# A change to a kernel

A Trainium2 kernel in Tile. Each change is traced through the code before it is run; then its result is given, and at the end why.

## The inputs

From the reference program:

~~~python
kernel_name = 'mk_adj_resnorm_d4_adj_256_8a2271'
~~~

The reference program's inputs, by name, type and shape:

~~~text
x: float32 [128, 64, 256]
adj: float32 [128, 64, 64]
nodemask: float32 [128, 64]
L0_gnn_W1: float32 [5, 256, 512]
L0_gnn_b1: float32 [5, 512]
L0_gnn_W2: float32 [5, 512, 256]
L0_gnn_b2: float32 [5, 256]
L0_gnn_fusion_w: float32 [5]
L1_gnn_W: float32 [256, 256]
L1_gnn_b: float32 [256]
L2_gnn_W: float32 [256, 256]
L2_gnn_conv_w: float32 [4]
L2_gnn_conv_b: float32 [1]
L3_gnn_weight: float32 [5, 256, 256]
L3_gnn_w_ih: float32 [768, 256]
L3_gnn_w_hh: float32 [768, 256]
L3_gnn_b_ih: float32 [768]
L3_gnn_b_hh: float32 [768]
~~~

## The kernel

This version passes the check below. Parts that the changes do not touch are left out, as marked.

~~~python
from contextlib import ExitStack, nullcontext
import numpy as np
import concourse.bass as bass
import concourse.tile as tile
from concourse import mybir
from concourse._compat import with_exitstack
F32 = mybir.dt.float32
AF = mybir.ActivationFunctionType
ALU = mybir.AluOpType
AX = mybir.AxisListType
PSUM = bass.MemoryType.PSUM
B, N, D, HID, L = 128, 64, 256, 512, 5
NG, NJ = 5, 25
GROUPS = [
    list(range(25)),
    [0, 1, 2, 3, 4, 5, 6, 7, 8],
    [0, 9, 10, 11, 12, 13, 14],
    [6, 7, 8, 12, 13, 14],
    [3, 4, 5, 9, 10, 11],
]
CB = 8
H = CB * N // 2
NCH = B // CB
NP = CB // 2
NE = 15
RUNS = [[(0, 25)], [(0, 9)], [(0, 1), (9, 6)], [(6, 3), (12, 3)], [(3, 3), (9, 3)]]
PER = [5, 14, 16, 21, 21]
TR = max(n * len(g) for n, g in zip(PER, GROUPS))
def kind(g, nb):
    return min(g, 3) + (g > 2 and nb < PER[g])
class Unit:
    def __init__(self, g, first):
        self.g, self.n = g, len(GROUPS[g])
        self.tiles = [(b, min(PER[g], B - b)) for b in range(first, min(B, first + 4 * PER[g]), PER[g])]
        self.rows = [nb * self.n for _, nb in self.tiles]
        self.off = [sum(self.rows[:t]) for t in range(len(self.tiles))]
        self.cols = sum(self.rows)
        self.b0, self.nb = first, sum(nb for _, nb in self.tiles)
        self.same, t = [], 0
        while t < len(self.tiles):
            nb = self.tiles[t][1]
            u = t + sum(m == nb for _, m in self.tiles[t:])
            self.same.append((slice(t, u), nb, nb * self.n, kind(g, nb)))
            t = u
UNITS = [Unit(g, b) for g in (1, 2, 3, 4, 0) for b in range(0, B, 4 * PER[g])]
NU = len(UNITS)
# ... lines 47 to 52 stand in the diff
    tc: tile.TileContext,
    x: bass.AP,
    adj: bass.AP,
# ... lines 56 to 75 left out
):
    nc = tc.nc
    wp = ctx.enter_context(tc.tile_pool(name="wp", bufs=1))
    small = ctx.enter_context(tc.tile_pool(name="small", bufs=4))
    keep = ctx.enter_context(tc.tile_pool(name="keep", bufs=1))
    pg = ctx.enter_context(tc.tile_pool(name="pg", bufs=5, space=PSUM))
    pt = ctx.enter_context(tc.tile_pool(name="pt", bufs=3, space=PSUM))
    dram = ctx.enter_context(tc.tile_pool(name="dram", bufs=1, space=bass.MemoryType.DRAM))
    def const(src, shape, name, eng=None, pool=wp):
        t = pool.tile(shape, F32, name=name)
        (eng or nc.sync).dma_start(t, src)
        return t
# ... lines 88 to 101 stand in the diff
        for p in range(n):
            nc.vector.bn_stats(st[:r, p, :], y[:r, p, :])
            nc.vector.bn_aggr(mv[:r, p, :], st[:r, p, :])
        ve = small.tile([128, NP], F32, name="ve")
        nc.vector.tensor_scalar(ve[:r, :n], mv[:r, :n, 1], EPS_LN, None, op0=ALU.add)
        return mv, ve
    def norm_root(mv, ve, by="v", n=NP, r=128):
        by = (by * n)[:n]
        rs = small.tile([128, NP], F32, name="rs")
        nc.gpsimd.tensor_tensor(rs[:r, :n], ve[:r, :n], mhalf[:r, :n], ALU.pow)
        nb = None
        if "a" in by:
            nb = small.tile([128, NP], F32, name="nb")
            nc.vector.scalar_tensor_tensor(nb[:r, :n], mv[:r, :n, 0], -1.0, rs[:r, :n], op0=ALU.mult, op1=ALU.mult)
        return mv, rs, nb
    def norm_apply(y, mv, rs, nb, by="v", n=NP, r=128):
        by = (by * n)[:n]
        for p in range(n):
            v = y[:r, p, :]
            if by[p] == "a":
                nc.scalar.activation(v, v, AF.Identity, bias=nb[:r, p : p + 1], scale=rs[:r, p : p + 1])
            else:
                e = nc.vector if by[p] == "v" else nc.gpsimd
                e.tensor_scalar(v, v, mv[:r, p, 0:1], rs[:r, p : p + 1], op0=ALU.subtract, op1=ALU.mult)
# ... lines 126 to 136 left out
    mhalf = wp.tile([128, NP], F32, name="mhalf")
# ... lines 138 to 141 left out
    def psum(name):
        return pt.tile([128, 512], F32, tag="pt", name=name)
# ... lines 144 to 149 left out
        aB = keep.tile([128, NP, N], F32, name="aB", bufs=1)
        ac = adj[c * CB : (c + 1) * CB].rearrange("(p two) n m -> two n p m", two=2)
        for two in range(2):
            b = slice(two * N, (two + 1) * N)
            nc.sync.dma_start(Ab[b, :, b], ac[two])
        for two in range(2):
# ... lines 156 to 162 left out
    def load_x(c):
        xt = keep.tile([128, NP, D], F32, name="xt", bufs=5)
        b = c * CB
        for two in range(2):
            for o, m, v in ((0, NJ, xa[b // XP][b % XP : b % XP + CB]), (NJ, N - NJ, xb[b : b + CB])):
                nc.sync.dma_start(
                    xt[two * N + o : two * N + o + m], v.rearrange("(p two) n d -> two n p d", two=2)[two]
                )
        xts[c] = xt
    def halves(x):
        return lambda q, k: x[:, q, k * 128 : (k + 1) * 128]
    def gather(src, m, name, pool=keep, tag="ag", bufs=1):
        a = pool.tile([128, 2, NP * 128], F32, tag=tag, name=name, bufs=bufs)
        for k in range(2):
            p = psum("pa")
            for q in range(NP):
                nc.tensor.matmul(p[:, q * 128 : (q + 1) * 128], src(q, k), m[:, q, :], start=True, stop=True)
            with tc.high_priority():
                nc.scalar.copy(a[:, k, :], p)
        return a
    adjs, xts = {}, {}
# ... lines 184 to 277 stand in the diff
        for g in gens:
            yield from g
    def const_later(src, shape, name):
        return const(src, shape, name, nc.gpsimd)
    ctx.enter_context(tc.manual_schedule(engines={mybir.EngineType.PE}))
    with ExitStack() as c0:
        w0 = c0.enter_context(tc.tile_pool(name="w0", bufs=1))
        work = c0.enter_context(tc.tile_pool(name="work0", bufs=1))
        W1 = w0.tile([128, NG, 2, HID], F32, name="W1")
        W2 = w0.tile([128, NG, 4, D], F32, name="W2")
        F = w0.tile([128, 2, B, NE], F32, name="F")
        later = {}
        loads, A, AG, HG, S2, Z, XO = {}, {}, {}, {}, {}, {}, {}
        def load0(i, after=None):
# ... lines 292 to 298 stand in the diff
            for t, (b0, nb) in enumerate(u.tiles):
                row = 0
# ... lines 301 to 307 stand in the diff
                    qx.dma_start(xg[rows, t, :], x[b, f, :])
            if after == "later":
# ... lines 310 to 314 left out
        def prep(i):
# ... lines 316 to 319 left out
            AT = work.tile([TR, 4, TR], F32, name="AT", bufs=4)
            p = psum0("pT").rearrange("p (t n) -> p t n", t=4)
            scale, last = [], evictions[-1] if evictions else None
            for ts, nb, r, k in u.same:
# ... lines 324 to 333 left out
                deg = small.tile([TR, w], F32, name="deg")
# ... lines 335 to 337 left out
                for ps in parts:
# ... lines 339 to 347 left out
                    for t in range(ps.start, ps.stop):
                        nc.tensor.transpose(p[:r, t, :r], A0[:r, t, :r], ident[:r, :r])
                    d = dinv[:, ps.start - ts.start : ps.stop - ts.start, None]
                    scale.append((AT[:r, ps, :r], p[:r, ps, :r], d.to_broadcast([r, n, r])))
# ... lines 352 to 357 stand in the diff
            AT, xg = A[i]
            ag0 = work.tile([128, 2, 512], F32, name="ag0", bufs=2)
            for ks in ((0, 1),) if not i else ((0,), (1,)):
                ps = [psum0("pa0") for _ in ks]
# ... lines 362 to 375 left out
            hg = (keep if i % 2 else work).tile([128, 4, 512], F32, tag="NI", name="hg", bufs=1)
# ... lines 377 to 463 left out
            t = keep.tile([128, NP, D], F32, tag="xt", name="xo", bufs=5)
# ... lines 465 to 472 left out
        zero = keep.tile([128, 4, 512], F32, tag="NI", name="zero", bufs=1)[:, 0, :]
        nc.vector.memset(zero, 0.0)
        eye0 = w0.tile([TR, 5, NJ], F32, name="eye0")
        block0 = w0.tile([TR, 5, TR], F32, name="block0")
# ... lines 477 to 479 left out
        for _ in range(WARM):
            nc.tensor.matmul(p, zero[:, :128], zero, start=True, stop=True)
        nc.scalar.dma_start(block0[:, 1:2], c_block0[:, 1:2])
        ident = const(c_ident, [128, 128], "ident", nc.scalar)
# ... lines 484 to 487 left out
        b2c = const(b2.rearrange("g (k p) -> p (g k)", p=128), [128, NG * 2], "b2", nc.scalar, w0)
        fw = spread(fusion_w, NG, "fw", w0, nc.scalar)
        def load_first(g):
            nc.sync.dma_start(W1[:, g], w1[g].rearrange("(k p) e -> p k e", p=128))
# ... lines 492 to 497 stand in the diff
                for k in range(2):
                    nc.tensor.matmul(
                        p[:, j, :], wls[l][:, k, j * 128 : (j + 1) * 128], ih[:, q, k, :], start=k == 0, stop=k == 1
# ... lines 501 to 505 left out
        def early_stage(i, place):
            for _ in range(places.count((i - g0, place))):
                next(early)
        def stage(f, i, first=0):
            if first <= i < NU:
# ... lines 511 to 518 stand in the diff
            early_stage(i, 0)
            stage(support, i)
# ... lines 521 to 524 left out
            stage(finish, i - 1, g0)
            early_stage(i, 1)
            if i == -1:
                hidden(0)
# ... lines 529 to 535 stand in the diff
                    later[1]()
# ... lines 537 to 553 stand in the diff
                        f(o)
            if i == 0:
                with tc.issue_after(evictions[-1].ins):
                    nc.vector.memset(F, 0.0)
                with tc.issue_after(evictions[2].ins):
# ... lines 559 to 567 left out
                    gw = w0.tile([128, NG], F32, name="gw")
                    nc.vector.tensor_scalar(gw, fe, fr, None, op0=ALU.mult)
                    gb2 = w0.tile([128, NG, 2], F32, name="gb2")
# ... lines 571 to 578 stand in the diff
                    L1W = const_later(l1w.rearrange("(k p) e -> p k e", p=128), [128, 2, D], "L1W")
                    L2W = const_later(l2wT.rearrange("(k p) e -> p k e", p=128), [128, 2, D], "L2W")
                    bih = const_later(bihT, [128, 6], "bih")
                    bhh = const_later(bhhT, [128, 6], "bhh")
                    mask = const_later(maskT, [128, B // 2], "mask")
                brz = wp.tile([128, 4], F32, name="brz")
            elif i == 4:
                with tc.issue_after(evictions[5].ins):
                    nc.vector.tensor_add(brz, bih[:, 0:4], bhh[:, 0:4])
# ... lines 588 to 606 stand in the diff
                for c in (0, 1):
                    load_x(c)
            elif i == g0 + 3:
                load_adj(1)
        for _ in early:
            pass
    work = ctx.enter_context(tc.tile_pool(name="work", bufs=1, reuse_waits="tile"))
    WHH = work.tile([128, 3, 7, 128], F32, name="WHH")
    V = [work.tile([128, 3, 7, 128], F32, name=f"V{l}") for l in range(L)]
# ... lines 616 to 621 left out
        wv = whhT.rearrange("(k p) (q e) -> k p q e", p=128, q=3)
# ... lines 623 to 646 left out
    def sums(a, name):
        t = work.tile([128, 4, H], F32, tag="T" + name, name="T" + name, bufs=2)
        nc.gpsimd.tensor_sub(t[:, 0:2, :], a[:, :, H:], a[:, 0, :].rearrange("p (s n) -> p s n", s=2))
        nc.gpsimd.tensor_sub(t[:, 2, :], a[:, 1, H:], t[:, 0, :])
        nc.gpsimd.tensor_sub(t[:, 3, :], a[:, 1, :H], t[:, 2, :])
        return t
    class Gates:
# ... lines 654 to 656 left out
        def multiply(self, bank, i):
            for g, side in enumerate(self.sides):
                for m, (w, q, a, t) in enumerate(side):
                    rhs = {
                        1: a[:, 0, :H], 2: a[:, 1, :H], 3: a[:, 1, H:], 4: t[:, 3, :], 5: t[:, 0, :], 6: t[:, 2, :],
                        7: t[:, 1, :],
                    }[i]
                    nc.tensor.matmul(
                        bank[:, g, :], w[:, q, i - 1, :], rhs, start=i in (1, 2, 5) and g == 0 and m == 0,
                        stop=m == len(side) - 1, skip_group_check=True,
                    )
# ... lines 668 to 694 stand in the diff
            self.xt, self.A01 = state.pop(c)
        def transpose(self, src, k, name):
            p = psum(name)
            for q in range(NP):
                nc.tensor.transpose(p[:, q * 128 : (q + 1) * 128], src(q, k), ident)
            return p
        def state_of_layer2(self, k):
            if k:
                self.hT = work.tile([128, 2, NP * 128], F32, tag="hT", name="hT", bufs=3)
            p = self.transpose(lambda q, k: self.xt[:, q, k * 128 : (k + 1) * 128], k, "pT3")
            nc.scalar.copy(self.hT[:, k, :], p)
            if not k:
# ... lines 707 to 712 stand in the diff
                    t.rearrange("p a q n -> p q a n"),
                    self.xt[:, :, j * 128 : (j + 1) * 128].rearrange("p q (a i) -> p q a i", a=NP),
                )
                hb = dram.tile([NP, NP, NP, 32, 32], F32, name="hb2", bufs=2)
# ... lines 717 to 726 stand in the diff
            if self.l:
                h = self.h
# ... lines 729 to 813 stand in the diff
                return
            j, f = part[i]
            for q in range(2):
                v = self.RZ[:, q, j, f]
                nc.scalar.activation(
                    v, self.g.a[:, q, :] if i == 4 else v, AF.Sigmoid, bias=brz[:, 2 * q + j : 2 * q + j + 1]
                )
            nc.scalar.activation(self.keep_n[:, j, f], v, AF.Identity, bias=1.0, scale=-1.0)
            (nc.vector if i == 3 else nc.gpsimd).tensor_mul(v, v, self.hT[:, j, f])
# ... lines 823 to 840 left out
            mv = small.tile([128, NP, 2], F32, name="mv")[:, :2]
# ... lines 842 to 855 left out
            rs = small.tile([128, NP], F32, name="rs")[:, :2]
# ... lines 857 to 862 left out
                nb = small.tile([128, NP], F32, name="nb")[:, :2]
# ... lines 864 to 877 left out
        def output(self):
            for q in range(NP):
                m = self.c * NP + q
                y = self.xt[:, q, :].rearrange("p (j a i) -> p j a i", j=2, a=NP)
# ... lines 882 to 888 stand in the diff
            elif norm:
                mv, rs, _ = norm
                nb = small.tile([128, NP], F32, name="nb")
                nc.vector.scalar_tensor_tensor(nb, mv[:, :, 0], -1.0, rs, op0=ALU.mult, op1=ALU.mult)
                with tc.issue_after(tanhs[-1].ins):
                    norm_apply(self.xt, mv, rs, nb, "a")
            else:
                layernorm(self.xt, "a")
            for h in range(2):
                nc.sync.dma_start(ov[self.c][:, 2 * h : 2 * h + 2], self.xt[:, 2 * h : 2 * h + 2])
    rows = []
    weights = fold()
    for c in (0, 1):
        for _ in range(4):
# ... lines 903 to 907 left out
        next(weights)
        rows[c].messages()
    for _ in weights:
# ... lines 911 to 974 stand in the diff
                for _ in filler:
                    pass
                u = s // L + 2
# ... lines 978 to 1000 stand in the diff
    norms.append(x.last_out(1))
    for half in range(2):
        x.last_store(half, *norms[half])
def _constants():
    ident = np.eye(128, dtype=np.float32)
    block = np.zeros((TR, 5, TR), np.float32)
    eye = np.zeros((TR, 5, NJ), np.float32)
    for g, nb in [(0, PER[0]), (1, PER[1]), (2, PER[2]), (3, PER[3]), (3, B % PER[3])]:
# ... lines 1009 to 1053 left out
~~~

## The check

Each version is built for the chip and then run in the instruction-level simulator with its race detector on. The run must end, and the outputs must be finite and agree with the reference within bounds. A version can fail by a data race, a semaphore race, a deadlock, NaN or inf, wrong values, a read of memory that it has not written, or a refusal by the build. The simulator fills memory that was never written with NaN and refuses most reads of bytes that still belong to an earlier tile. Tile gives a tile its slot at its first write; tiles of one tag take their slots in the order in which the code first writes them, while other ready work may be reordered; a deadlock over slots is found when the kernel is built. The race detector takes semaphore waits and drains, with what follows from them, as order. Queue order serves between TensorE's matmuls and transposes, except in the row-tile case below; on another engine it does not order a compute instruction's write after an earlier compute instruction's read, whatever the distance. It also counts as data races, when nothing orders them, two engines on one PSUM bank and 32-partition quadrant, reads included; two matmuls from different row tiles of one tiling mode into one bank and quadrant; and two Pool instructions in which different Q7 cores both read or both write the same 16 partitions, the cores being counted from each operand's start partition. A wait on an engine's compute instruction covers its earlier compute instructions. Most reads of SBUF or PSUM bytes last written under another tensor's name are refused, padding included.

## Change 1, to the kernel above

~~~diff
--- before.py
+++ after.py
@@ -47,6 +47,29 @@
 XP = 40
 EPS_LN = 1e-5
 WARM = 4
+ORDERS = {
+    "p": """
+u3 u4 R1 r1 t7 p R2 u7 l R5 h f0 f1 e R6 r6 d0 N1 A2 n1 N2 B2 p S2 N6 R7 X2 r7
+n6 T2 p N5 R4 y A7 U2 N7 S7 n7 p S4 R3 B7 A3 N4 S3 X7 d1 N3 B3 X3 X4 G p T4 T3
+""",
+    "8": """
+u4 l R1 R5 R2 t7 u3 f0 u7 e r1 R6 f1 N1 h p n1 p N2 d1 A2 r6 B2 N6 S2 d0 R7 N5
+r7 X2 p n6 A7 R4 N7 p y n7 R3 B7 S4 S7 N4 A3 T2 X7 X4 N3 S3 B3 X3 U2 p T4 G T3
+""",
+    "9": """
+u4 t7 l R1 R5 p R2 r1 u7 A2 u3 f0 h d0 R6 f1 p r6 p N1 d1 n1 N2 S2 B2 X2 R7 N6
+r7 N5 n6 T2 N7 A7 U2 y R4 n7 R3 p S4 S7 e B7 N4 A3 S3 G N3 p X7 X4 B3 X3 p T4
+T3
+""",
+    "0": """
+l u4 t7 u3 R1 u7 R5 f0 R2 r1 R6 f1 N1 A2 h n1 r6 N2 S2 N6 R7 n6 B2 y N5 r7 p X2
+N7 d0 T2 A7 n7 p B7 p e d1 U2 S7 R4 R3 A3 G S4 N4 p S3 N3 B3 X4 X3 T4 X7 T3
+""",
+    "1": """
+u4 p t7 u3 f0 R1 R2 u7 R5 h l r1 f1 R6 r6 N1 N2 e n1 A2 N6 d0 R7 S2 B2 n6 r7 N5
+p A7 N7 X2 n7 d1 T2 y p R4 B7 p R3 S7 A3 U2 S4 N3 B3 N4 S3 G X7 X3 X4 T4 T3 p
+""",
+}
 @with_exitstack
 def gnn_stack(
     ctx: ExitStack,
@@ -88,14 +111,18 @@
     def spread(src, n, name, pool=wp, eng=None):
         return const(bass.AP(tensor=src.tensor, offset=src.offset, ap=[[0, 128], [1, n]]), [128, n], name, eng, pool)
     powers, evictions, relus, tanhs = [], [], [], []
-    def inv_sqrt(v, n, p, name):
+    def inv_sqrt_begin(v, n, p, name):
         s = small.tile([p, n], F32, name=name + "s")
         nc.vector.scalar_tensor_tensor(s, v, 0.0, v, op0=ALU.is_equal, op1=ALU.add)
         r = small.tile([p, n], F32, name=name + "r")
         powers.append(nc.gpsimd.tensor_tensor(r, s, mhalf[:p, :n], ALU.pow))
+        return v, r, n, p, name
+    def inv_sqrt_end(v, r, n, p, name):
         o = small.tile([p, n], F32, name=name + "o")
         nc.vector.scalar_tensor_tensor(o, v, 0.0, r, op0=ALU.not_equal, op1=ALU.mult)
         return o
+    def inv_sqrt(*a):
+        return inv_sqrt_end(*inv_sqrt_begin(*a))
     def norm_stats(y, n=NP, r=128):
         st = small.tile([128, NP, 6], F32, name="st")
         mv = small.tile([128, NP, 2], F32, name="mv")
@@ -184,94 +211,118 @@
     state = {}
     Ab = keep.tile([128, NP, 128], F32, name="Ab")
     AT1 = keep.tile([128, NP, 128], F32, name="AT1")
+    poly0 = keep.tile([128, NP, 128], F32, name="poly0")
     def mid(c, first=False):
         aB = adjs.pop(c)
         A01 = keep.tile([128, NP, 128], F32, name="A01", bufs=4)
-        with tc.issue_after(evictions[-1].ins):
-            for two in range(2):
-                b = slice(two * N, (two + 1) * N)
-                nc.vector.transpose(AT1[b, :, b], aB[b])
-        nc.vector.tensor_scalar(A01, Ab, 0.0, None, op0=ALU.not_equal)
+        with tc.issue_after(evictions[-1].ins) if first else nullcontext():
+            aT = keep.tile([128, NP, N], F32, name="aT", bufs=1)
+            nc.vector.transpose(aT, aB)
+        with tc.issue_after(evictions[-1].ins) if first else nullcontext():
+            nc.vector.tensor_scalar(A01, Ab, 0.0, None, op0=ALU.not_equal)
+        if not first:
+            yield
         rsum = small.tile([128, NP], F32, name="rsum")
-        with tc.issue_after(evictions[-1].ins):
+        with tc.issue_after(evictions[-1].ins) if first else nullcontext():
             nc.vector.tensor_reduce(rsum, Ab, AX.X, ALU.add)
         rdeg = small.tile([128, NP], F32, name="rdeg")
         nc.vector.tensor_scalar(rdeg, rsum, 1.0, None, op0=ALU.add)
+        root = inv_sqrt_begin(rdeg, NP, 128, "d1")
         rinv = small.tile([128, NP], F32, name="rinv")
         nc.vector.tensor_scalar(rinv, rsum, 1e-9, None, op0=ALU.add)
         nc.vector.reciprocal(rinv, rinv)
         nc.vector.tensor_scalar(rsum, rsum, 1e-9, None, op0=ALU.add)
-        dg = keep.tile([128, NP, 128], F32, name="dg", bufs=1)
+        if not first:
+            yield
+        dg = keep.tile([128, NP, N], F32, name="dg", bufs=1)
         nc.vector.tensor_mul(
-            dg, ident[:, None, :].to_broadcast([128, NP, 128]), rsum[:, :, None].to_broadcast([128, NP, 128])
+            dg, eyec[:, None, :].to_broadcast([128, NP, N]), rsum[:, :, None].to_broadcast([128, NP, N])
         )
+        poly = keep.tile([128, NP, N], F32, tag="poly", name="poly3", bufs=2)
+        nc.scalar.activation(poly, dg, AF.Identity, scale=cw[:, 2:3])
         An = keep.tile([128, NP, 128], F32, name="An", bufs=1)
         nc.vector.tensor_mul(An, Ab, rinv[:, :, None].to_broadcast([128, NP, 128]))
         yield
-        poly = keep.tile([128, NP, 128], F32, tag="poly", name="poly3", bufs=2)
-        nc.scalar.activation(poly, dg, AF.Identity, scale=cw[:, 2:3])
-        dinv1 = inv_sqrt(rdeg, NP, 128, "d1")
+        dinv1 = inv_sqrt_end(*root)
         with tc.high_priority():
-            nc.vector.scalar_tensor_tensor(poly, AT1, cw[:, 3:4], poly, op0=ALU.mult, op1=ALU.add)
-        nc.vector.tensor_add(AT1, AT1, ident[:, None, :].to_broadcast([128, NP, 128]))
+            nc.vector.scalar_tensor_tensor(poly, aT, cw[:, 3:4], poly, op0=ALU.mult, op1=ALU.add)
+        if not first:
+            yield
+        nc.vector.tensor_add(aT, aT, eyec[:, None, :].to_broadcast([128, NP, N]))
         for two in range(2):
             b = slice(two * N, (two + 1) * N)
-            nc.vector.tensor_mul(AT1[b, :, b], AT1[b, :, b], dinv1[b, :, None].to_broadcast([N, NP, N]))
+            nc.vector.tensor_mul(AT1[b, :, b], aT[b], dinv1[b, :, None].to_broadcast([N, NP, N]))
         yield
-        xt = xts.pop(c)
-        p = psum("pp").rearrange("p (q n) -> p q n", q=NP)
-        for q in range(NP):
-            nc.tensor.matmul(p[:, q, :], An[:, q, :], poly[:, q, :], start=True, stop=True)
-        poly = keep.tile([128, NP, 128], F32, tag="poly", name="poly1", bufs=2)
-        with tc.high_priority():
-            nc.vector.scalar_tensor_tensor(poly, dg, cw[:, 1:2], p, op0=ALU.mult, op1=ALU.add)
-        ag = gather(halves(xt), AT1, "ag1")
-        if not first:
-            yield
-        nc.vector.tensor_add(xt, xt, l1bs[:, None, :].to_broadcast([128, NP, D]))
-        p = psum("pp").rearrange("p (q n) -> p q n", q=NP)
-        for q in range(NP):
-            nc.tensor.matmul(p[:, q, :], An[:, q, :], poly[:, q, :], start=True, stop=True)
-        poly = keep.tile([128, NP, 128], F32, tag="poly", name="poly0", bufs=2)
-        with tc.high_priority():
-            nc.vector.scalar_tensor_tensor(poly, dg, cw[:, 0:1], p, op0=ALU.mult, op1=ALU.add)
-        yield
-        for u in range(NP // 2):
+        def power(poly, k):
+            p = psum("pp")[:, : NP * N].rearrange("p (q n) -> p q n", q=NP)
+            for q in range(NP):
+                nc.tensor.matmul(p[:, q, :], An[:, q, :], poly[:, q, :], start=True, stop=True)
+            if k:
+                poly = keep.tile([128, NP, N], F32, tag="poly", name=f"poly{k}", bufs=2)
+                with tc.high_priority():
+                    nc.vector.scalar_tensor_tensor(poly, dg, cw[:, k : k + 1], p, op0=ALU.mult, op1=ALU.add)
+                return poly
+            for two in range(2):
+                b = slice(two * N, (two + 1) * N)
+                with tc.high_priority():
+                    nc.vector.scalar_tensor_tensor(
+                        poly0[b, :, b], dg[b], cw[b, 0:1], p[b], op0=ALU.mult, op1=ALU.add
+                    )
+            return poly0
+        def product(u, W):
             p = psum("pd").rearrange("p (q d) -> p q d", q=2)
             for h in range(2):
                 q = 2 * u + h
                 for k in range(2):
                     nc.tensor.matmul(
-                        p[:, h, :], ag[:, k, q * 128 : (q + 1) * 128], L1W[:, k, :], start=k == 0, stop=k == 1
+                        p[:, h, :], ag[:, k, q * 128 : (q + 1) * 128], W[:, k, :], start=k == 0, stop=k == 1
                     )
+            return p
+        xt = xts.pop(c)
+        poly = power(poly, 1)
+        if not first:
+            yield
+        ag = gather(halves(xt), AT1, "ag1")
+        if not first:
+            yield
+        nc.vector.tensor_add(xt, xt, l1bs[:, None, :].to_broadcast([128, NP, D]))
+        if not first:
+            yield
+        poly = power(poly, 0)
+        yield
+        for u in range(NP // 2):
+            p = product(u, L1W)
             for h in range(2):
                 q = 2 * u + h
                 nc.vector.scalar_tensor_tensor(
                     xt[:, q, :], p[:, h, :], dinv1[:, q : q + 1], xt[:, q, :], op0=ALU.mult, op1=ALU.add
                 )
+            if not first:
+                yield
         norm = norm_stats(xt)
+        norm = norm_root(*norm)
         yield
-        norm_apply(xt, *norm_root(*norm))
+        norm_apply(xt, *norm)
         yield
         ag = gather(halves(xt), poly, "ag2")
         yield
         for u in range(NP // 2):
-            p = psum("pd").rearrange("p (q d) -> p q d", q=2)
-            for h in range(2):
-                q = 2 * u + h
-                for k in range(2):
-                    nc.tensor.matmul(
-                        p[:, h, :], ag[:, k, q * 128 : (q + 1) * 128], L2W[:, k, :], start=k == 0, stop=k == 1
-                    )
+            p = product(u, L2W)
             v = keep.tile([128, 2, D], F32, name="v", bufs=1)
             for h in range(2):
                 q = 2 * u + h
-                nc.scalar.activation(v[:, h, :], p[:, h, :], AF.Identity, bias=cb, scale=rinv[:, q : q + 1])
-            nc.vector.scalar_tensor_tensor(v, v, 0.2, v, op0=ALU.mult, op1=ALU.max)
+                nc.scalar.activation(
+                    v[:, h, :], p[:, h, :], AF.Prelu, bias=cb, scale=rinv[:, q : q + 1], alpha=0.2
+                )
+            if not first:
+                yield
             nc.vector.tensor_add(xt[:, 2 * u : 2 * u + 2, :], v, xt[:, 2 * u : 2 * u + 2, :])
+        if not first:
+            yield
         norm = norm_stats(xt)
+        norm = norm_root(*norm)
         yield
-        norm_apply(xt, *norm_root(*norm))
+        norm_apply(xt, *norm)
         state[c] = (xt, A01)
         yield
     def both(*gens):
@@ -292,7 +343,7 @@
             u = UNITS[i]
             qa = {0: [nc.sync, nc.scalar, nc.gpsimd, nc.sync], 1: [nc.sync, nc.scalar]}.get(i, [nc.sync])
             qx = nc.gpsimd if i < 3 else nc.sync
-            a = work.tile([TR, 4, NJ], F32, name="a", bufs=3)
+            a = work.tile([TR, 4, NJ], F32, name="a", bufs=3) if u.g == 1 else None
             xg = work.tile([TR, 4, D], F32, name="xg", bufs=6)
             w = u.n if u.g < 2 else NE
             runs = []
@@ -301,7 +352,7 @@
                 for f, m in RUNS[u.g]:
                     runs.append((slice(row, row + nb * m), t, slice(b0, b0 + nb), slice(f, f + m)))
                     row += nb * m
-            for rows, t, b, f in runs:
+            for rows, t, b, f in runs if u.g == 1 else ():
                 qa[t % len(qa)].dma_start(a[rows, t, :w], adj[b, f, 0:w])
             def nodes():
                 for rows, t, b, f in runs:
@@ -352,6 +403,75 @@
             for v in scale:
                 with tc.high_priority():
                     evictions.append(nc.vector.tensor_mul(*v))
+            A[i] = AT, xg
+        def norm_all():
+            nc.vector.tensor_add(AL, AL, eye1[:, None, :].to_broadcast([128, 32, 32]))
+            deg, s, r = (AU.rearrange("p b n -> p (b n)")[:, 128 * v : 128 * v + 128] for v in range(3))
+            all_deg, deg = deg, deg.rearrange("p (g b) -> p g b", g=4)
+            seg = AU[:, 16:20, :].rearrange("p b n -> p (b n)").rearrange("p (b s) -> p b s", s=4)
+            nc.vector.tensor_reduce(seg, AL[:, :, 3:15].rearrange("p b (s m) -> p b s m", m=3), AX.X, ALU.add)
+            nc.vector.tensor_add(deg[:, 2, :], seg[:, :, 1], seg[:, :, 3])
+            nc.vector.tensor_add(deg[:, 3, :], seg[:, :, 0], seg[:, :, 2])
+            nc.vector.tensor_add(deg[:, 1, :], seg[:, :, 2], seg[:, :, 3])
+            nc.vector.tensor_add(deg[:, 1, :], deg[:, 1, :], AL[:, :, 0])
+            nc.vector.tensor_reduce(deg[:, 0, :], AL[:, :, 0:NJ], AX.X, ALU.add)
+            nc.vector.scalar_tensor_tensor(s, all_deg, 0.0, all_deg, op0=ALU.is_equal, op1=ALU.add)
+            o = w0.tile([128, 128], F32, name="roots")
+            return all_deg, s, r, o
+        def norm_root_of(g, all_deg, s, r, o):
+            v = slice(32 * max(g - 1, 0), 32 * max(g - 1, 0) + 32)
+            powers.append(nc.gpsimd.tensor_tensor(r[:, v], s[:, v], mhalf[:, :1].to_broadcast([128, 32]), ALU.pow))
+            nc.vector.scalar_tensor_tensor(o[:, v], all_deg[:, v], 0.0, r[:, v], op0=ALU.not_equal, op1=ALU.mult)
+            return o
+        def norm_group(g, dinv):
+            n, o = len(GROUPS[g]), 0
+            d = dinv.rearrange("p (g b) -> p g b", g=4)[:, max(g - 1, 0), :, None]
+            S = AS[len(nts) % 2]
+            for f, m in RUNS[g]:
+                nc.vector.tensor_mul(S[:, :, f : f + m], AL[:, :, f : f + m], d.to_broadcast([128, 32, m]))
+            nc.vector.transpose(AU.rearrange("p b n -> p (b n)"), S.rearrange("p b n -> p (b n)"))
+            t = S
+            for f, m in RUNS[g]:
+                nc.vector.tensor_mul(t[:, :, o : o + m], AU[:, :, f : f + m], d.to_broadcast([128, 32, m]))
+                o += m
+            nts[g] = []
+            for f, m in RUNS[g]:
+                nt = dram.tile([B, m, n], F32, name=f"nt{g}{f}")
+                for v in range(4):
+                    nc.sync.dma_start(
+                        nt[32 * v : 32 * v + 32].rearrange("b j i -> j b i"), t[32 * v + f : 32 * v + f + m, :, :n]
+                    )
+                nts[g].append(nt)
+        def load_turned(i):
+            u = UNITS[i]
+            a = work.tile([TR, 4, NJ], F32, name="a", bufs=3)
+            for ts, nb, _, _ in u.same:
+                row, b0 = 0, u.tiles[ts.start][0]
+                w = ts.stop - ts.start
+                for nt, (_, m) in zip(nts[u.g], RUNS[u.g]):
+                    nc.sync.dma_start(
+                        a[row : row + nb * m, ts, : u.n],
+                        nt.rearrange("b m n -> (b m) n")[b0 * m : (b0 + w * nb) * m].rearrange("(t r) n -> r t n", t=w),
+                    )
+                    row += nb * m
+            turned[i] = a
+        def spread_out(i):
+            u = UNITS[i]
+            xg = loads.pop(i)[1]
+            a = turned.pop(i)
+            AT = work.tile([TR, 4, TR], F32, name="AT", bufs=4)
+            for ts, nb, r, k in u.same:
+                o, c, w = 0, 0, ts.stop - ts.start
+                for _, m in RUNS[u.g]:
+                    with tc.high_priority():
+                        last = nc.vector.tensor_mul(
+                            AT[:r, ts, o : o + nb * m].rearrange("p t (b n) -> p t b n", n=m),
+                            a[:r, ts, None, c : c + m].to_broadcast([r, w, nb, m]),
+                            block0[:r, None, k, o : o + nb * m].rearrange("p t (b n) -> p t b n", n=m)
+                            .to_broadcast([r, w, nb, m]),
+                        )
+                    o, c = o + nb * m, c + m
+                evictions.append(last)
             A[i] = AT, xg
         def aggregate(i):
             u = UNITS[i]
@@ -492,6 +612,11 @@
         def load_second(g):
             nc.sync.dma_start(W2[:, g], w2[g].rearrange("(k p) e -> p k e", p=128))
         load_first(1)
+        nts, turned = {}, {}
+        r1 = keep.tile([128, 2, 1024], F32, tag="RZ", name="AL", bufs=2).rearrange("p s (b n) -> p s b n", b=32)
+        r2 = keep.tile([128, 2, 1024], F32, tag="RZ", name="AU", bufs=2).rearrange("p s (b n) -> p s b n", b=32)
+        AL, AU, AS = r1[:, 0], r1[:, 1], [r2[:, 0], r2[:, 1]]
+        eye1 = w0.tile([128, 32], F32, name="eye1")
         def products(l, q):
             p = psum0("pf").rearrange("p (j e) -> p j e", j=2)
             for j in range(2):
@@ -511,8 +636,17 @@
                 f(i)
         g0 = next(i for i, u in enumerate(UNITS) if u.g == 0)
         for i in range(-2, NU + 1):
+            if i == 0:
+                with tc.issue_after(evictions[-1].ins):
+                    roots = norm_all()
+            if 0 <= i < 4:
+                g = (2, 3, 4, 0)[i]
+                norm_group(g, norm_root_of(g, *roots))
+            stage(load_turned, i + 3, 3)
             if i >= 0:
                 stage(load0, i + 3)
+            if i > 0:
+                stage(spread_out, i + 2)
             stage(add, i - 1)
             if i:
                 stage(aggregate, i + 1)
@@ -529,7 +663,8 @@
                 with tc.issue_after(evictions[1].ins):
                     prep(1)
             else:
-                stage(prep, i + 2)
+                if i <= 0:
+                    prep(i + 2)
                 stage(hidden, i + 1)
             if i == -2:
                 with tc.issue_after(powers[0].ins):
@@ -537,17 +672,32 @@
                 nc.scalar.dma_start(block0[:, 2:3], c_block0[:, 2:3])
                 load_second(1)
                 load0(2, powers[0])
+                with tc.issue_after(powers[0].ins):
+                    nc.gpsimd.memset(r2, 0.0)
+                    for v in range(4):
+                        b = slice(32 * v, 32 * v + 32)
+                        nc.gpsimd.dma_start(eye1[b], c_ident[b, b])
+                for v in range(4):
+                    b = slice(32 * v, 32 * v + 32)
+                    nc.sync.dma_start(AL[b], adj[b, 0:32, 0:32].rearrange("b i j -> i b j"))
                 load_first(2)
             elif i == -1:
+                with tc.issue_after(powers[-1].ins):
+                    nc.gpsimd.memset(F, 0.0)
                 load_second(2)
                 load_first(3)
                 for ks in (slice(3, 5), slice(0, 1)):
                     nc.sync.dma_start(block0[:, ks], c_block0[:, ks])
             elif i == 0:
                 load_second(3)
+                pass
             elif i < 5:
                 (load_first, load_second)[(i - 1) % 2]((4, 0)[(i - 1) // 2])
             early_stage(i, 2)
+            if i > 4:
+                with tc.issue_after(powers[-1].ins):
+                    for m in moves[3 * (i - 5) : 3 * (i - 4)]:
+                        nc.gpsimd.dma_start(*m)
             for f, j in ((store_others, i - 1), (others, i), (load_others, i + 2)):
                 for o in range(10):
                     if min(o + 1, 9) == j:
@@ -571,8 +721,12 @@
                     nc.vector.tensor_mul(gb2, b2c.rearrange("p (g k) -> p g k", k=2), gw[:, :, None].to_broadcast([128, NG, 2]))
             elif i == 1:
                 with tc.issue_after(powers[-1].ins):
-                    for t in (Ab, AT1):
+                    for t in (Ab, AT1, poly0):
                         nc.gpsimd.memset(t, 0.0)
+                    eyec = wp.tile([128, N], F32, name="eyec")
+                    for two in range(2):
+                        b = slice(two * N, (two + 1) * N)
+                        nc.gpsimd.dma_start(eyec[b], c_ident[b, b])
                     cw = spread(conv_w, 4, "cw", eng=nc.gpsimd)
                     cb = spread(conv_b, 1, "cb", eng=nc.gpsimd)
                     l1bs = spread(l1b, D, "l1bs", eng=nc.gpsimd)
@@ -588,19 +742,17 @@
                 ih = keep.tile([128, 4, 2, D], F32, tag="RZ", name="ih", bufs=2)
                 wl = keep.tile([128, 4, 2, D], F32, tag="RZ", name="wl", bufs=2)
                 wls = [wl[:, l] for l in range(4)] + [ih[:, 3]]
-                with tc.issue_after(powers[-1].ins):
-                    for q in range(3):
-                        nc.gpsimd.dma_start(ih[:, q], wihT[:, q * D : (q + 1) * D].rearrange("(k p) e -> p k e", p=128))
-                    for l in range(L):
-                        if l:
-                            wv = wlT[l].rearrange("(k p) (j a i) -> p k j a i", p=128, j=2, a=NP)
-                            for k in range(2):
-                                for j in range(2):
-                                    nc.gpsimd.dma_start(
-                                        wls[l][:, k].rearrange("p (a j i) -> p j a i", a=NP, j=2)[:, j], wv[:, k, j]
-                                    )
-                        else:
-                            nc.gpsimd.dma_start(wls[l], wlT[l].rearrange("(k p) e -> p k e", p=128))
+                moves = []
+                for q in range(3):
+                    moves.append((ih[:, q], wihT[:, q * D : (q + 1) * D].rearrange("(k p) e -> p k e", p=128)))
+                for l in range(L):
+                    if l:
+                        wv = wlT[l].rearrange("(k p) (j a i) -> p k j a i", p=128, j=2, a=NP)
+                        for k in range(2):
+                            for j in range(2):
+                                moves.append((wls[l][:, k].rearrange("p (a j i) -> p j a i", a=NP, j=2)[:, j], wv[:, k, j]))
+                    else:
+                        moves.append((wls[l], wlT[l].rearrange("(k p) e -> p k e", p=128)))
             elif i == g0:
                 load_adj(0)
             elif i == g0 + 1:
@@ -668,27 +820,20 @@
         def bank(self, s):
             return pg.tile([128, 2, H], F32, tag="pg", name=f"p{s}{self.name}")
         def product(self, i):
-            C = self.C
             if i == 1:
                 self.a = self.bank("a")
-            if i in (1, 6, 7, 4):
-                self.multiply(self.a, i)
-                if i != 4:
-                    c = self.copies[i] = work.tile([128, 2, H], F32, tag="copy", name=f"c{i}", bufs=4)
-                    with tc.high_priority():
-                        nc.scalar.copy(c, self.a)
-                if i == 7:
-                    nc.vector.tensor_add(C[:, :, 1, H:], self.d, self.copies.pop(7))
-            elif i == 2:
-                b = self.bank("b")
-                self.multiply(b, i)
-                nc.vector.tensor_add(C[:, :, 0, :H], b, self.copies.pop(1))
-            else:
-                if i == 5:
-                    self.d = self.bank("d")
-                self.multiply(self.d, i)
-                if i == 3:
-                    nc.vector.tensor_add(C[:, :, 0, H:], self.d, self.copies.pop(6))
+            if i == 2:
+                self.b = self.bank("b")
+            if i == 5:
+                self.d = self.bank("d")
+            self.multiply(self.b if i == 2 else self.d if i in (5, 3) else self.a, i)
+        def copy(self, i):
+            c = self.copies[i] = work.tile([128, 2, H], F32, tag="copy", name=f"c{i}", bufs=4)
+            with tc.high_priority():
+                nc.scalar.copy(c, self.a)
+        def sum(self, i):
+            v = self.C[:, :, 1, H:] if i == 7 else self.C[:, :, 0, :H] if i == 2 else self.C[:, :, 0, H:]
+            nc.vector.tensor_add(v, self.b if i == 2 else self.d, self.copies.pop({7: 7, 2: 1, 3: 6}[i]))
     class Chunk:
         def __init__(self, c):
             self.c, self.l, self.last = c, 0, False
@@ -707,6 +852,7 @@
                 self.th = sums(self.hT, "h")
         def state_by_transfer(self):
             self.hT = work.tile([128, 2, NP * 128], F32, tag="hT", name="hT", bufs=3)
+            hbs = []
             for j in range(2):
                 t = work.tile([128, NP, NP, 32], F32, tag="flip2", name="flip2", bufs=2)
                 nc.vector.transpose(
@@ -717,10 +863,12 @@
                 nc.sync.dma_start(
                     hb.rearrange("a q r i n -> (r i) (a q) n"), t.rearrange("p a q n -> p (a q) n")
                 )
+                hbs.append(hb)
+            for j in range(2):
                 for a in range(NP):
                     nc.sync.dma_start(
                         self.hT[32 * a : 32 * (a + 1), j, :].rearrange("p (g n) -> p g n", n=32),
-                        hb[a].rearrange("q r i n -> i (q r) n"),
+                        hbs[j][a].rearrange("q r i n -> i (q r) n"),
                     )
         def messages(self):
             src = halves(self.xt)
@@ -729,85 +877,76 @@
                 src = lambda q, k: h[:, q, 2 * k : 2 * k + 2, :]
             self.agg = gather(src, self.A01, "agg", work, "agg", 2)
             self.ta = sums(self.agg, "a")
-        def rz(self, i):
-            if i == 1:
+        def begin(self, name):
+            if name == "rz":
                 self.RZ = keep.tile([128, 2, 2, NP * 128], F32, tag="RZ", name="RZ", bufs=2)
                 self.g = Gates(
                     self.RZ, [[(WHH, q, self.hT, self.th), (V[self.l], q, self.agg, self.ta)] for q in (0, 1)], "rz"
                 )
-            self.g.product(i)
-            if self.last:
-                self.last_rz(i)
+            else:
+                self.NI = keep.tile([128, 2, 2, NP * 128], F32, tag="NI", name="NI", bufs=1)
+                self.gn = Gates(
+                    self.NI, [[(V[self.l], 2, self.agg, self.ta)], [(WHH, 2, self.hT, self.th)]], "n"
+                )
+                self.hn = self.NI[:, 1]
+                if self.l < L - 1:
+                    self.hn = work.tile([128, 2, NP * 128], F32, tag="hT", name="hn", bufs=3)
+        def part(self, i):
+            return {2: (0, slice(0, H)), 7: (1, slice(H, 2 * H)), 4: (1, slice(0, H)), 3: (0, slice(H, 2 * H))}[i]
         def sigmoid(self, i):
-            j, f = {2: (0, slice(0, H)), 7: (1, slice(H, 2 * H)), 4: (1, slice(0, H)), 3: (0, slice(H, 2 * H))}[i]
+            j, f = self.part(i)
             for q in range(2):
                 v = self.RZ[:, q, j, f]
                 nc.scalar.activation(
                     v, self.g.a[:, q, :] if i == 4 else v, AF.Sigmoid, bias=brz[:, 2 * q + j : 2 * q + j + 1]
                 )
-        def n(self, i):
-            if i == 1:
-                self.NI = keep.tile([128, 2, 2, NP * 128], F32, tag="NI", name="NI", bufs=1)
-                self.gn = Gates(
-                    self.NI, [[(V[self.l], 2, self.agg, self.ta)], [(WHH, 2, self.hT, self.th)]], "n"
-                )
-            self.gn.product(i)
-        def new(self, i):
-            I, n = self.NI[:, 0], self.NI[:, 1]
-            lo, hi = slice(0, H), slice(H, 2 * H)
-            if i == 2:
-                if self.l < L - 1:
-                    self.hn = work.tile([128, 2, NP * 128], F32, tag="hT", name="hn", bufs=3)
-                else:
-                    self.hn = n
-                self.reset(0, lo, I[:, 0, lo], n[:, 0, lo])
-                self.update(0, lo)
-            elif i == 7:
-                self.reset(1, hi, I[:, 1, hi], n[:, 1, hi])
-                self.update(1, hi)
-            elif i == 4:
-                with tc.high_priority():
-                    self.reset(1, lo, self.gn.a[:, 0, :], self.gn.a[:, 1, :])
-                    self.update(1, lo)
-                    self.flip(0)
-            elif i == 3:
-                with tc.high_priority():
-                    self.reset(0, hi, I[:, 0, hi], n[:, 0, hi])
-                    self.update(0, hi)
-                    self.flip(1)
-                if self.l < L - 1:
-                    self.hT = self.hn
-                    self.th = sums(self.hT, "h")
+        def gate(self, i):
+            j, f = self.part(i)
+            if i == 4:
+                self.reset(j, f, self.gn.a[:, 0, :], self.gn.a[:, 1, :])
+            else:
+                self.reset(j, f, self.NI[:, 0, j, f], self.NI[:, 1, j, f])
+        def tanh(self, i):
+            j, f = self.part(i)
+            n = self.NI[:, 1, j, f]
+            nc.scalar.activation(n, n, AF.Tanh, bias=bih[:, 4 + j : 5 + j])
+        def update(self, i):
+            j, f = self.part(i)
+            n, d, z = self.NI[:, 1, j, f], self.RZ[:, 0, j, f], self.RZ[:, 1, j, f]
+            nc.vector.tensor_sub(d, self.hT[:, j, f], n)
+            nc.vector.tensor_mul(d, d, z)
+            nc.vector.tensor_add(self.hn[:, j, f], d, n)
+        def end(self):
+            if self.l < L - 1:
+                self.hT = self.hn
+                self.th = sums(self.hT, "h")
         def flip(self, half):
             if self.c == NCH - 2 and self.l == L - 1:
                 return
             if not half:
-                self.h = work.tile([128, NP, NP, 64], F32, name="h", bufs=2)
+                self.h, self.hb = work.tile([128, NP, NP, 64], F32, name="h", bufs=2), []
             t = work.tile([128, NP, 2, 2, 32], F32, tag="flip", name="flip", bufs=2)
             nc.vector.transpose(
                 t.rearrange("p r q j f -> p q j r f"),
                 self.hn[:, :, half * H : (half + 1) * H].rearrange("p j (q r f) -> p q j r f", q=2, r=NP),
             )
             hb = dram.tile([NP, 2, NP, 32, 64], F32, name="hb", bufs=4)
+            self.hb.append(hb)
             nc.sync.dma_start(
                 hb.rearrange("r q a n c -> (a n) (r q) c"), t.rearrange("p r q j f -> p (r q) (j f)")
             )
+        def fetch(self, half):
+            if self.c == NCH - 2 and self.l == L - 1:
+                return
             for r in range(NP):
                 nc.sync.dma_start(
                     self.h[32 * r : 32 * (r + 1), 2 * half : 2 * half + 2].rearrange("p q a c -> p (q a) c"),
-                    hb[r].rearrange("q a n c -> n (q a) c"),
+                    self.hb[half][r].rearrange("q a n c -> n (q a) c"),
                 )
         def reset(self, j, f, i, h):
             n, r = self.NI[:, 1], self.RZ[:, 0]
             nc.vector.scalar_tensor_tensor(n[:, j, f], h, bhh[:, 4 + j : 5 + j], r[:, j, f], op0=ALU.add, op1=ALU.mult)
             nc.vector.tensor_add(n[:, j, f], i, n[:, j, f])
-        def update(self, j, f=slice(0, 2 * H)):
-            e = nc.vector
-            n, d, z = self.NI[:, 1, j, f], self.RZ[:, 0, j, f], self.RZ[:, 1, j, f]
-            nc.scalar.activation(n, n, AF.Tanh, bias=bih[:, 4 + j : 5 + j])
-            e.tensor_sub(d, self.hT[:, j, f], n)
-            e.tensor_mul(d, d, z)
-            e.tensor_add(self.hn[:, j, f], d, n)
         def last_rz(self, i):
             part = {2: (0, slice(0, H)), 7: (1, slice(H, 2 * H)), 4: (1, slice(0, H)), 3: (0, slice(H, 2 * H))}
             if i not in part:
@@ -882,7 +1021,17 @@
                 h = self.h[:, q].rearrange("p a (j i) -> p j a i", j=2)
                 for j in range(2):
                     nc.vector.scalar_tensor_tensor(y[:, j], h[:, j], mask[:, m : m + 1], y[:, j], op0=ALU.mult, op1=ALU.add)
-            self.norm = norm_stats(self.xt)
+                if q % 2:
+                    yield
+            norm = norm_stats(self.xt)
+            norm = norm_root(*norm)
+            yield
+            mv, rs, _ = norm
+            nb = small.tile([128, NP], F32, name="nb")
+            nc.vector.scalar_tensor_tensor(nb, mv[:, :, 0], -1.0, rs, op0=ALU.mult, op1=ALU.mult)
+            self.norm = mv, rs, nb
+            self.close()
+            yield
         def close(self, norm=None):
             if self.c < NCH - 2:
                 norm_apply(self.xt, *self.norm, "a")
@@ -911,64 +1060,60 @@
         pass
     load_adj(2)
     load_x(2)
-    before = ended = closing = None
-    coming = []
+    before = None
+    coming, outputs = [], []
     filler = iter(())
+    def piece():
+        while outputs:
+            try:
+                return next(outputs[0])
+            except StopIteration:
+                outputs.pop(0)
+        next(filler, None)
     def step(s):
-        nonlocal before, ended, closing, filler
+        nonlocal before, filler
         x, w = rows[s % 2], before
         nxt = coming.pop() if coming else None
-        x.rz(1)
+        do = {
+            "R": lambda i: (i == 1 and x.begin("rz"), x.g.product(i)),
+            "N": lambda i: (i == 1 and x.begin("n"), x.gn.product(i)),
+            "r": lambda i: x.g.copy(i), "n": lambda i: x.gn.copy(i),
+            "A": lambda i: x.g.sum(i), "B": lambda i: x.gn.sum(i),
+            "S": x.sigmoid, "X": x.gate, "T": x.tanh, "U": x.update, "F": x.flip,
+        }
         if w:
-            w.new(3)
-        if closing:
-            closing.close()
-        closing, ended = ended, None
-        if nxt:
-            nxt.th = sums(nxt.hT, "h")
-        x.rz(2)
-        x.rz(5)
-        if s % (2 * L):
-            next(filler, None)
-        x.rz(6)
-        x.sigmoid(2)
-        x.n(1)
-        x.n(2)
-        x.rz(7)
-        x.new(2)
-        c = s // (2 * L) * 2 + {3: 3, 8: 4}.get(s % (2 * L), NCH)
-        if c < NCH:
-            load_adj(c)
-            load_x(c)
-        x.n(6)
-        x.sigmoid(7)
-        if closing:
-            closing.norm = norm_root(*closing.norm, "a")
-        if x.l == L - 1 and x.c + 2 < NCH:
-            coming.append(Chunk(x.c + 2))
-            coming[-1].state_by_transfer()
-        x.n(5)
-        x.rz(4)
-        x.sigmoid(4)
-        next(filler, None)
-        x.n(7)
-        x.rz(3)
-        if w and w.l < L - 1:
-            w.l += 1
-            w.messages()
-        elif w:
-            if nxt:
-                nxt.messages()
-                rows[(s + 1) % 2] = nxt
-            w.output()
-            ended = w
-        x.sigmoid(3)
-        x.new(7)
-        x.n(4)
-        x.n(3)
-        x.new(4)
+            do |= {"x": w.gate, "t": w.tanh, "u": w.update, "f": w.flip, "d": w.fetch}
+        for o in ORDERS[{8: "8", 9: "9", 0: "0", 1: "1"}.get(s % (2 * L), "p")].split():
+            k, i = o[0], int(o[1:] or 0)
+            if k in do:
+                do[k](i)
+            elif k == "e" and w:
+                w.end()
+            elif k == "h" and nxt:
+                nxt.th = sums(nxt.hT, "h")
+            elif k == "p":
+                piece()
+            elif k == "l":
+                c = s // (2 * L) * 2 + {3: 3, 8: 4}.get(s % (2 * L), NCH)
+                if c < NCH:
+                    load_adj(c)
+                    load_x(c)
+            elif k == "y" and x.l == L - 1 and x.c + 2 < NCH:
+                coming.append(Chunk(x.c + 2))
+                coming[-1].state_by_transfer()
+            elif k == "G" and w:
+                if w.l < L - 1:
+                    w.l += 1
+                    w.messages()
+                else:
+                    if nxt:
+                        nxt.messages()
+                        rows[(s + 1) % 2] = nxt
+                    outputs.append(w.output())
         before = x
-    ordered = {mybir.EngineType.Activation, mybir.EngineType.SP, mybir.EngineType.Pool}
+    ordered = {
+        mybir.EngineType.Activation, mybir.EngineType.SP, mybir.EngineType.Pool, mybir.EngineType.DVE,
+    }
     with tc.manual_schedule(engines=ordered):
         for s in range(NCH * L - 1):
             if s % (2 * L) == 0:
@@ -978,23 +1123,36 @@
                 if u < NCH:
                     filler = both(mid(u), mid(u + 1))
             step(s)
+        while outputs:
+            piece()
     x, w = rows[1], before
     x.last = True
     x.keep_n = keep.tile([128, NP, D], F32, tag="xt", name="wz", bufs=5).rearrange("p q d -> p (q d)")
     x.keep_n = x.keep_n.rearrange("p (j n) -> p j n", j=2)
-    x.rz(1)
-    w.new(3)
-    x.rz(2)
+    x.begin("rz")
+    def rz(i):
+        x.g.product(i)
+        if i in (1, 6, 7):
+            x.g.copy(i)
+        if i in (2, 7, 3):
+            x.g.sum(i)
+        x.last_rz(i)
+    rz(1)
+    with tc.high_priority():
+        for o in ORDERS["9"].split():
+            if o[0] in "xtu":
+                {"x": w.gate, "t": w.tanh, "u": w.update}[o[0]](int(o[1:]))
+    rz(2)
     x.hn = work.tile([128, 2, NP * 128], F32, tag="hT", name="hn", bufs=3)
     x.NI = keep.tile([128, 2, 2, NP * 128], F32, tag="NI", name="NI", bufs=1)
     for i in (6, 5, 7):
-        x.rz(i)
+        rz(i)
     w.turn(1)
-    x.rz(4)
+    rz(4)
     w.turn(0)
     norm = norm_root(*norm_stats(w.xt))
     x.last_n(0)
-    x.rz(3)
+    rz(3)
     x.last_n(1)
     norms = [x.last_out(0)]
     w.close(norm)
~~~

### Trace

1. Hunks in order.
- `ORDERS`: per-step token strings.
- `inv_sqrt` split into begin and end.
- `mid`: new `poly0`, `aT` and `eyec`; `dg` and `poly` narrowed to N columns; Prelu; more yields.
- `load0`: `a` is loaded only for group 1.
- New `norm_all`, `norm_root_of`, `norm_group`, `load_turned`, `spread_out` (DRAM tiles `nt`, tags `a` and `AT`).
- `r1` and `r2` on tag RZ (bufs=2); `eye1`.
- Stage loop: new calls, memsets, `AL` loads, a Pool memset of `F`, deferred `moves`.
- `Gates` split into product, copy and sum.
- `state_by_transfer` and `flip`/`fetch` split.
- `output` becomes a generator; `step` is token-driven; DVE joins `ordered`; the tail is rewritten.

2. Units. Group 1: 4·14=56, starts 0, 56, 112, giving units 0-2. Group 2: 64, units 3-4. Groups 3 and 4: 84, units 5-6 and 7-8. Group 0: 20, seven units, 9-15. So NU=16 and g0=9. `prep` now runs only for i=-2..0, which is units 0-2, the units that still load `a`.

3. Is `nts[g]` ready before `load_turned`? `norm_group` runs for g=2, 3, 4, 0 at i=0..3. `load_turned(i+3)` takes unit 3 at i=0 (g2), unit 5 at i=2 (g3, made at i=1), unit 7 at i=4 and unit 9 at i=6. `spread_out(i+2)` starts with unit 3 at i=1, after `turned[3]` was set at i=0. At most two turned `a` tiles are live against bufs=3.

4. Reads in `norm_all`. `AL[b]` is loaded for v=0..3, covering 128 partitions × 32 × 32. `eye1[b]` covers all four blocks. `seg` is `AU` flat columns 512..639; deg, s and r are columns 0..383. All four `deg[:, g, :]` are written before `s` reads `all_deg`.

5. Does the transpose into `AU` destroy deg, s and r? `nc.vector.transpose(AU.rearrange("p b n -> p (b n)"), S...)` writes all 1024 columns of `AU`, which include deg (0..127), s (128..255) and r (256..383).
- i=0: `norm_root_of(2)` has `v`=32..64 and reads `s[:, v]` and `all_deg[:, v]`. Both are valid. `norm_group(2)` then overwrites all of `AU`.
- i=1: `norm_root_of(3)` has `v`=64..96 and reads `s[:, 64:96]`, which is `AU` flat 192..223, that is `AU[:, 6, :]`. It also reads `all_deg[:, 64:96]`, which is `AU[:, 2, :]`. Both now hold the transposed scaled adjacency of group 2.
- Tile orders these accesses in code order, since all belong to tile `r1`. This is a stale value and not a race, and the tensor name is unchanged.

6. What do those bytes hold? `S` is `AS[0]`, zeroed by `nc.gpsimd.memset(r2, 0.0)`. Only columns f in {0, 9..14} were then written with `AL*d`. The 32×32 block transpose gives `AU[32v+j, b, i] = S[32v+i, b, j]`. Partitions with j outside {0, 9..14} therefore hold exactly 0.0 in every column.
- Group 3 uses nodes 6-8 and 12-14. On partitions 6, 7, 8 of each quadrant, `s` is 0.
- `tensor_tensor(r[:, v], s[:, v], mhalf, ALU.pow)` then computes 0 to the power in `mhalf`. That value is set in left-out lines; `inv_sqrt` uses it as the inverse square root exponent, so the result is +inf.
- The zero guard, `scalar_tensor_tensor(s, all_deg, 0.0, all_deg, is_equal, add)`, ran once in `norm_all`, and its result has been overwritten.
- `o[:, v] = (all_deg != 0) * r` gives 0·inf = NaN on those partitions.

7. Does the NaN reach the output? `norm_group(3)` computes `S[:, :, f:f+m] = AL * d`, NaN on partitions 6..8 and every other zero row. The transpose spreads it into columns i. `t[:, :, o:o+m] = AU[:, :, f:f+m] * d` carries it, and the DMA stores `t[32v+f : 32v+f+m, :, :n]` into `nt36`. `load_turned(5)` and `spread_out(5)` multiply it into `AT`, where the 0/1 mask `block0` leaves NaN as NaN. `aggregate` then feeds it to matmuls, and groups 4 and 0 repeat the fault. This is certain on every schedule.

8. In-place use of `S` as `t`. The transpose reads `S` before the multiplies overwrite it, in tracked order. `AS[0]` is reused at g=4 with leftover columns, but those only reach partitions that the stores skip when they lie outside the runs. The `t` stores are ordered by Tile before the reuse.

9. Tag RZ, bufs=2. `r2` is first written at i=-2 by the memset, before `AL[b]`, and both get slots. `ih` and `wl` are first written by `moves` from i=5, after the last `r1`/`r2` access at i=3. The list holds 3+1+16=20 moves, issued three per trip for i=5..11. The placement of `early_stage` is left out. All four tiles are 8 KiB per partition.

10. `mid` shapes.
- `aT` [128,4,64] is a block transpose of `aB`; the layout of `aB` is left out.
- `power`: `An[:, q, :]` (128×128, block-diagonal) times `poly[:, q, :]` (128×64) goes into 4×64=256 PSUM columns.
- `poly0` off-diagonal blocks are zeroed at i=1.
- `cw[b, 0:1]`, `dg[b]` and `p[b]` start on the same partition, with one PSUM input.
- Prelu takes `alpha`, a ScalarE operand.
- `eyec` is written at i=1, before the first `mid`.

11. Step order, string "p". `t7` precedes `u7`. `u3 u4 u7` finish `w.hn` before `f0`, `f1` and `e`; `U2` and `T3`, `T4` came in the previous step. In bank `a`, `R1 r1 R6 r6 R7 r7 R4` alternate correctly. `A2` follows `R2` and `r1`; `A7` comes after `R5` and before `R3`; `A3` comes after `R3`. The same holds for N/B.
- NI has bufs=1: `B2` first writes the new tile after `u3 u4 u7`, and at l=4 after `f0 f1`. In "9" and "0" `B2` follows `f1`.
- pg has 5 slots for six banks: rz `b` is released by `A2`. In "p", banks are written in the order R1, R2, R5, N1, N2, N5. `A2` is coded before `N5`, so the sixth bank has a slot.
- Copies: c1, c6 and n1 are live, `A2` and `B2` free two, then r7, n6 and n7 follow with `A7` in between. The peak is c6, c7, n6, n7 = 4.

12. Double memset of `F` (Pool at i=-1, DVE at i=0): a tracked write-after-write on one tile, so Tile orders it.

13. Weighing. The overwrite of deg, s and r in step 5 is certain, and it produces inf and then NaN at i=1, early in the run. A slot deadlock or a space refusal from the rescheduled main loop is possible but not shown by the printed lines. The forecast is that NaN turns up on the way and in the output.

Verdict before the run: it produces NaN or inf (chance of passing: 4 in 100).

### Result

The version produced NaN or inf.

~~~text
NonfiniteError: AL_131 has 3968 nonfinite elements, 96.875%
~~~

## Why change 1 failed

Another version passed the same check. Against the failing version:

~~~diff
--- before.py
+++ after.py
@@ -312,8 +312,9 @@
             for h in range(2):
                 q = 2 * u + h
                 nc.scalar.activation(
-                    v[:, h, :], p[:, h, :], AF.Prelu, bias=cb, scale=rinv[:, q : q + 1], alpha=0.2
+                    v[:, h, :], p[:, h, :], AF.Identity, bias=cb, scale=rinv[:, q : q + 1]
                 )
+                nc.vector.scalar_tensor_tensor(v[:, h], v[:, h], 0.2, v[:, h], op0=ALU.mult, op1=ALU.max)
             if not first:
                 yield
             nc.vector.tensor_add(xt[:, 2 * u : 2 * u + 2, :], v, xt[:, 2 * u : 2 * u + 2, :])
@@ -406,7 +407,8 @@
             A[i] = AT, xg
         def norm_all():
             nc.vector.tensor_add(AL, AL, eye1[:, None, :].to_broadcast([128, 32, 32]))
-            deg, s, r = (AU.rearrange("p b n -> p (b n)")[:, 128 * v : 128 * v + 128] for v in range(3))
+            roots = w0.tile([128, 3, 128], F32, name="roots")
+            deg, s, r = (roots[:, v] for v in range(3))
             all_deg, deg = deg, deg.rearrange("p (g b) -> p g b", g=4)
             seg = AU[:, 16:20, :].rearrange("p b n -> p (b n)").rearrange("p (b s) -> p b s", s=4)
             nc.vector.tensor_reduce(seg, AL[:, :, 3:15].rearrange("p b (s m) -> p b s m", m=3), AX.X, ALU.add)
@@ -416,13 +418,12 @@
             nc.vector.tensor_add(deg[:, 1, :], deg[:, 1, :], AL[:, :, 0])
             nc.vector.tensor_reduce(deg[:, 0, :], AL[:, :, 0:NJ], AX.X, ALU.add)
             nc.vector.scalar_tensor_tensor(s, all_deg, 0.0, all_deg, op0=ALU.is_equal, op1=ALU.add)
-            o = w0.tile([128, 128], F32, name="roots")
-            return all_deg, s, r, o
-        def norm_root_of(g, all_deg, s, r, o):
+            return all_deg, s, r
+        def norm_root_of(g, all_deg, s, r):
             v = slice(32 * max(g - 1, 0), 32 * max(g - 1, 0) + 32)
             powers.append(nc.gpsimd.tensor_tensor(r[:, v], s[:, v], mhalf[:, :1].to_broadcast([128, 32]), ALU.pow))
-            nc.vector.scalar_tensor_tensor(o[:, v], all_deg[:, v], 0.0, r[:, v], op0=ALU.not_equal, op1=ALU.mult)
-            return o
+            nc.vector.scalar_tensor_tensor(s[:, v], all_deg[:, v], 0.0, r[:, v], op0=ALU.not_equal, op1=ALU.mult)
+            return s
         def norm_group(g, dinv):
             n, o = len(GROUPS[g]), 0
             d = dinv.rearrange("p (g b) -> p g b", g=4)[:, max(g - 1, 0), :, None]
~~~

The deciding rule comes from the code: `deg`, `s` and `r` are columns 0..383 of `AU`, and `norm_group` runs `nc.vector.transpose(AU.rearrange("p b n -> p (b n)"), ...)` over all 1024 columns. `norm_all`, with its `is_equal` zero guard, runs once, at i=0.

At i=1, `norm_root_of(3)` reads `s[:, 64:96]`, which is `AU[:, 6, :]` and now holds group 2's transposed `S`. Only columns 0 and 9..14 of the zeroed `AS[0]` were filled, so 25 of 32 partitions per quadrant are zero.

The message names no instruction. It is likely the `ALU.pow` result `r[:, v]`, which lies in `r1`, named "AL": 128×32 = 4096 elements, and 3968/4096 = 96.875%. The zero partitions give 100×32 = 3200. The other 768, of the remaining 896, likely come from zero or negative entries; `adj` and the value of `mhalf` are not printed.

The repair is a cure. `roots = w0.tile([128, 3, 128], F32, name="roots")` holds `deg`, `s` and `r` where no transpose writes. The result goes into `s[:, v]` after the power has read it, one disjoint slice per group. `seg` stays in `AU` but is consumed inside `norm_all`. The passing version also replaces `AF.Prelu` in `mid` by `AF.Identity` and a VectorE `max`. That hunk writes `v`, not the tile named "AL" that the message reports, and the passing run does not show whether the Prelu form of step 10 is sound.

A chip would be harmed too (not run): groups 3, 4 and 0 are scaled from overwritten degrees, whatever Pool returns for a zero base.

The trace in hindsight. Step 5 decided it, and step 6 followed it to the power of zero. Step 6 took the exponent in `mhalf` from left-out lines; steps 9 and 10 rested on them for `early_stage` and `aB`.

Step 11 miscounts string "p". "c1, c6 and n1 are live" is false, since `A2` precedes `n1`. "The peak is c6, c7, n6, n7 = 4" is false, since `A7` precedes `n7`; the peak is 3.

The version built and ran, which settles step 13's doubts on a slot deadlock and on space. The message likely falls on `r`, so the 0·inf product and step 7's path to the output were likely not run.

To carry over. When scratch values are carved as views out of a larger tile and computed once before a loop, list every write to that tile inside the loop and compare its columns with what the second trip reads. Tile orders such accesses, so the overwrite shows as bad values and not as a race.
